# A change to a kernel

A Trainium2 kernel in raw Bass. Each change is traced through the code before it is run; then its result is given, and at the end why.

## The inputs

The reference program's inputs, by name, type and shape:

~~~text
x: float32 [12500, 64]
src: int32 [212500]
dst: int32 [212500]
edge_attr_32: float32 [212500, 32]
edge_type_200: int32 [212500]
L0_gnn_r: float32 [200, 64]
L0_gnn_W: float32 [64, 64]
L1_gnn_W1: float32 [64, 160]
L1_gnn_b1: float32 [64]
L1_gnn_W2: float32 [64, 64]
L1_gnn_b2: float32 [64]
L1_gnn_w_ih: float32 [192, 64]
L1_gnn_w_hh: float32 [192, 64]
L1_gnn_b_ih: float32 [192]
L1_gnn_b_hh: float32 [192]
L2_gnn_W1: float32 [64, 128]
L2_gnn_b1: float32 [128]
L2_gnn_W2: float32 [128, 64]
L2_gnn_b2: float32 [64]
L2_gnn_eps: float32 [1]
L3_gnn_W_l: float32 [64, 64]
L3_gnn_b_l: float32 [64]
L3_gnn_W_r: float32 [64, 64]
~~~

## The kernel

This version passes the check below. Parts that the changes do not touch are left out, as marked.

~~~python
from contextlib import ExitStack
import concourse.bass as bass
from concourse import mybir
ALU = mybir.AluOpType
ACT = mybir.ActivationFunctionType
AX_X = mybir.AxisListType.X
F32 = mybir.dt.float32
BF16 = mybir.dt.bfloat16
I32 = mybir.dt.int32
P = 128
N_NODES = 12500
N_EDGES = 212500
F = 64
EDGE_F = 32
HID = 128
J = 104
NP = J * P
JG = 4
GN = JG * P
# ... lines 20 to 22 left out
K = 8
ST = K * P
SUPERS = -(-N_EDGES // ST)
SUPERS += SUPERS % 2
HALF = SUPERS // 2
TILES = SUPERS * K
EP = TILES * P
PAD_NODE = N_NODES
JU = -(-(PAD_NODE + 1) // P)
# ... lines 32 to 34 left out
GT = 4
SPAN_GROUPS = GT * P
SPAN_ROWS = SHARE * SPAN_GROUPS
SPANS = -(-(-(-(EP + (SHARE - 1) * JU * P) // SPAN_ROWS)) // 4) * 4
SORTED_ROWS = SPANS * SPAN_ROWS
FILLS = 16
FILL_ROWS = SORTED_ROWS // (FILLS * P)
PACK2 = 2 * P
PACK = 2 * P
W = 80
ENDS = W + EDGE_F + 1
BASE_MAX = NP - P
EPS = 1e-5
# ... lines 48 to 53 stand in the diff
assert SPAN_GROUPS * SPANS * SHARE >= EP + (SHARE - 1) * JU * P and JU * P <= NP
assert SUPERS % RING == 0 and SPANS % RING == 0 and 0 < LAST_TILES <= K
assert GROUPS % 2 == 0 and J % CHUNKS == 0 and PAD_NODE + P <= NP <= PACK * W and HALF <= P
def need(eng, sem, value):
    if not (isinstance(value, int) and value <= 0):
        eng.wait_ge(sem, value)
def first_then_loop(eng, n):
    yield 0
    with eng.Fori(1, n) as i:
        yield i
def first_loop_last(eng, n):
    yield 0
    with eng.Fori(1, n - 1) as i:
        yield i
    yield n - 1
def tiles_of(s):
    return LAST_TILES if isinstance(s, int) and s == SUPERS - 1 else K
def gnn_kernel(nc, x_in, src_steps, src_rows, src_cols, dst_cols, edge_t, w0bd, w1ab, w1c, w2x, wihx, whx,
               w21, b21, w22, b22, eps_in, wl3, wr3b, out):
    with ExitStack() as ctx:
        def sb(c, name, shape, dt=F32):
            return c.enter_context(nc.sbuf_tensor(name, shape, dt))
        def psum(c, name, shape, dt=F32):
            return c.enter_context(nc.psum_tensor(name, shape, dt))
        def lasting_sem(name):
            return ctx.enter_context(nc.semaphore(name))
        stage_sems = []
        def sem(name):
            stage_sems.append(nc.alloc_semaphore(name=name))
            return stage_sems[-1]
# ... lines 84 to 94 left out
        lo_tab = nc.dram_tensor("lo_tab", [SUPERS + 1, ST], BF16).ap()
# ... lines 96 to 99 left out
        h_nm = sb(ctx, "h_nm", [P, J, F])
        acc_t = sb(ctx, "acc_t", [P, NP])
        dstf = sb(ctx, "dstf", [P, TILES + K])
# ... lines 103 to 105 left out
        base_all = sb(ctx, "base_all", [P, SUPERS + 1])
        meta = sb(ctx, "meta", [1, SUPERS], I32)
        meta_lag = sb(ctx, "meta_lag", [1, SUPERS], I32)
        cumx = sb(ctx, "cumx", [1, SUPERS], I32)
        ident = sb(ctx, "ident", [P, P])
        identb = sb(ctx, "identb", [P, P], BF16)
        iotab = sb(ctx, "iotab", [P, P], BF16)
        pidx = sb(ctx, "pidx", [P, 1])
# ... lines 114 to 128 left out
        def hold(eng, semaphore, value):
            if not (isinstance(value, int) and value <= 0):
                eng.wait_ge(semaphore, value)
                eng.sem_inc(passed, 1)
        sent = [lasting_sem(f"sent{r}") for r in range(RING)]
        idx = sb(ctx, "idx", [P, RING, K], I32)
# ... lines 135 to 141 left out
        class Norm:
# ... lines 143 to 159 left out
            def variance(self, dve, c):
# ... lines 161 to 164 left out
                dve.tensor_scalar(st[:, 3, cc], st[:, 2, cc], 1.0 / F, EPS, ALU.mult, ALU.add).then_inc(var_ready, 1)
            def rescale(self, dve, c):
# ... lines 167 to 170 left out
                dve.scalar_tensor_tensor(out=h_nm[:, cc, :], in0=h_nm[:, cc, :], scalar=0.0,
                                         in1=st[:, 1, cc, None].to_broadcast([P, width, F]), op0=ALU.max,
                                         op1=ALU.mult).then_inc(normed, 1)
# ... lines 174 to 184 left out
            def store(self, sp, table):
                for c, cc in enumerate(self.chunks):
                    sp.wait_ge(normed, self.chunks_before + c + 1)
                    sp.dma_start(by_node(table)[:, cc, :], h_nm[:, cc, :]).then_inc(table_stored, 16)
# ... lines 189 to 194 left out
        with ExitStack() as ph:
# ... lines 196 to 231 left out
            src_in, dst_in, x_loaded, w_loaded, biases_in = (
                sem("src_in"), sem("dst_in"), sem("x_loaded"), sem("w_loaded"), sem("biases_in"))
            iotas, zeros_ready, zeroed, idents = sem("iotas"), sem("zeros_ready"), sem("zeroed"), sem("idents")
            prep, fill_cleared, rows_in, rows_masked, lo_rows_ready, lo_stored, shares, shares_summed = (
                sem(n) for n in ("prep", "fill_cleared", "rows_in", "rows_masked", "lo_rows_ready", "lo_stored", "shares",
                                 "shares_summed"))
            ranges_ready, ranges_turned, range_cols, ranges_spread = (
                sem("ranges_ready"), sem("ranges_turned"), sem("range_cols"), sem("ranges_spread"))
            los, his, counted = sem("los"), sem("his"), sem("counted")
            zero_ready, his_coded, deg_ready, deg_rooted = (
                sem("zero_ready"), sem("his_coded"), sem("deg_ready"), sem("deg_rooted"))
            srcf_ready, dstf_ready, tails_set, pool_coded = (
                sem("srcf_ready"), sem("dstf_ready"), sem("tails_set"), sem("pool_coded"))
            b2_negated, gate_folded, gate_kept = sem("b2_negated"), sem("gate_folded"), sem("gate_kept")
            summed, mean_ready, x_centered, x_squared, x_rooted, rstd_ready, x_scaled = (
                sem("summed"), sem("mean_ready"), sem("x_centered"), sem("x_squared"), sem("x_rooted"), sem("rstd_ready"),
                sem("x_scaled"))
            dinv_ready, dinv_turned = sem("dinv_ready"), sem("dinv_turned")
            def stretch(eng, low, high):
                if low == 0:
                    yield 0
                    low = 1
                with eng.Fori(low, high) as i:
                    yield i
            with nc.Block() as block:
                @block.sync
                def _(sp):
# ... lines 259 to 268 left out
                    sp.dma_start(lo_tab[SUPERS:SUPERS + 1, :], rows_lo[0:1, 0, :]).then_inc(lo_stored, 16)
                    for c, end in enumerate(ends):
                        cc = slice(ends[c - 1] if c else 0, end)
                        sp.wait_ge(x_scaled, end)
                        sp.dma_start(by_node(u_tab)[:, cc, :], h_nm[:, cc, :]).then_inc(table_stored, 16)
# ... lines 274 to 342 left out
                def _(dve):
# ... lines 344 to 357 left out
                    def one_hots(low, high):
                        for i in stretch(dve, low, high):
                            for b in range(2):
                                u = 2 * i + b
                                tiles = bass.ds(u * UT, UT)
                                hold(dve, counted, u - 1)
                                dve.tensor_tensor(one_lo[:, b, :, :, :], iota_k[:, None, :, :].to_broadcast([P, K, P, 2]),
                                                  src_lo[:, tiles].rearrange("p (q k) -> p q k", k=2)[:, :, None, :]
                                                  .to_broadcast([P, K, P, 2]), ALU.is_equal).then_inc(los, 1)
                                dve.tensor_tensor(one_hi[:, b, :, :, :], iota_k[:, None, 0:JU, :].to_broadcast([P, K, JU, 2]),
                                                  hi_b[:, tiles].rearrange("p (q k) -> p q k", k=2)[:, :, None, :]
                                                  .to_broadcast([P, K, JU, 2]), ALU.is_equal).then_inc(his, 1)
# ... lines 370 to 510 left out
        def window_parts_of(s, eng, table=meta):
            word = eng.value_load(table[0:1, bass.ds(s, 1)], min_val=0, max_val=BASE_MAX * PACK + PACK - 1)
            return word // PACK, word % PACK
        def window_parts(i, b, eng, table=meta):
# ... lines 515 to 521 left out
        with ExitStack() as ph:
            rel = sb(ph, "rel", [P, 2, K])
# ... lines 524 to 547 left out
            win_x, rel_f, rel_ready, dst_spread, hot_ready, consts_set = (
# ... lines 549 to 798 left out
        with ExitStack() as ph:
# ... lines 800 to 803 left out
            hot = sb(ph, "hot0", [P, RING, GT, P])
# ... lines 805 to 815 left out
            ps_seg = psum(ph, "ps_seg0", [P, RING, 4, P])
            ps_iota = psum(ph, "ps_iota0", [P, 4, P])
            ps_base = psum(ph, "ps_base0", [P, 4 * P])
            landed = [sem(f"s0_landed{r}") for r in range(RING)]
            hot_ready = [sem(f"s0_hot_ready{b}") for b in range(2)]
# ... lines 821 to 829 left out
            with nc.Block() as block:
# ... lines 831 to 853 left out
                def _(dve):
                    def one_hots(r, base):
                        return dve.scalar_tensor_tensor(
                            out=hot[:, r, :, :], in0=ps_iota[:, 0:1, :].to_broadcast([P, GT, P]), scalar=base,
                            in1=kept_nodes[:, r, :, None].to_broadcast([P, GT, P]), op0=ALU.add, op1=ALU.is_equal)
# ... lines 859 to 882 left out
                    def add_pairs(i, r, s):
# ... lines 884 to 887 left out
                        if r % 2 == 0:
                            hold(dve, nodes_kept, s + 1)
                            one_hots(r, span_base[:, bass.ds(s, 1)]).then_inc(hot_ready[0], 1)
                    dve.tensor_copy(ps_iota[:, 0, :], iotab[:, :]).then_inc(iota_set, 1)
                    dve.memset(one_row[:, :], 1.0).then_inc(one_set, 1)
                    dve.memset(heads[:, SPANS:SPANS + 1], float(PAD_NODE)).then_inc(tail_set, 1)
                    dve.tensor_copy(iota_a[:, :], iotab[:, :]).then_inc(iota_set, 1)
                    dve.wait_ge(iota_set, 1)
                    dve.wait_ge(tail_set, 1)
                    dve.wait_ge(heads_in, 16)
                    dve.tensor_tensor(more_r[:, 0, :], heads[:, 1:SPANS + 1], heads[:, 0:SPANS],
                                      ALU.subtract).then_inc(meta_step, 1)
                    dve.wait_ge(meta_step, 1)
                    dve.tensor_scalar(more_r[:, 1, :], more_r[:, 0, :], 7, None, ALU.arith_shift_right).then_inc(meta_step, 1)
# ... lines 902 to 904 left out
                    dve.scalar_tensor_tensor(out=span_meta[:, :], in0=heads[:, 0:SPANS], scalar=float(PACK2),
                                             in1=head_rows[:, 0, :], op0=ALU.mult, op1=ALU.add).then_inc(meta_step, 1)
# ... lines 907 to 909 left out
                    dve.tensor_tensor(more_r[:, 0, :], head_rows[:, 1, :], head_rows[:, 0, :],
                                      ALU.subtract).then_inc(meta_step, 1)
# ... lines 912 to 925 left out
                def _(act):
                    act.wait_ge(iota_set, 2)
                    act.wait_ge(base_kept, 1)
                    for i in first_then_loop(act, SPAN_TURNS):
                        for r in range(RING):
# ... lines 931 to 933 left out
                            nc.scalar.activation(kept_nodes[:, r, :], landed_rows[:, r, :, 0, F],
                                                 ACT.Copy).then_inc(nodes_kept, 1)
# ... lines 936 to 950 left out
                            nc.scalar.activation(hot[:, r, :, :], off_sq[:, :, :], ACT.Relu, bias=1.0,
                                                 scale=-1.0).then_inc(hot_ready[1], 1)
                @block.tensor
                def _(pe):
# ... lines 955 to 959 left out
                    def further_products(b, s):
# ... lines 961 to 967 left out
                        pe.sem_inc(seg_past, 1)
# ... lines 969 to 986 left out
        with ExitStack() as ph:
# ... lines 988 to 997 left out
            out_ready, upd_ready, x_updated = (sem(f"n0_{n}") for n in ("out_ready", "upd_ready", "x_updated"))
            turned, turned_copied, ab_done, ab_copied = (
                sem(f"n0_{n}") for n in ("turned", "turned_copied", "ab_done", "ab_copied"))
            ab_out = [sem(f"n0_ab_out{b}") for b in range(3)]
            def chunk_of(g):
                return sum(g >= e for e in ends)
            with nc.Block() as block:
                @block.sync
                def _(sp):
                    load_first_indices(sp)
                    for g in range(GROUPS):
                        sp.wait_ge(ab_copied, g + 1)
                        for end, tab in enumerate((a_tab, b_tab)):
                            rows_of = tab[g * GN:(g + 1) * GN, :].rearrange("(j p) f -> p j f", p=P)
                            sp.dma_start(rows_of, ab[:, g % 3, end, :, :]).then_inc(ab_out[g % 3], 16)
# ... lines 1013 to 1015 left out
                def _(pool):
                    for g in range(GROUPS):
                        cols = slice(g * JG, (g + 1) * JG)
# ... lines 1019 to 1022 left out
                def _(dve):
                    for g in range(GROUPS):
# ... lines 1025 to 1027 left out
                        dve.tensor_tensor(upd[:, g % 3, :, :], ps_out[:, g % AB, 0:JG, :],
                                          dinv[:, g * JG:(g + 1) * JG, None].to_broadcast([P, JG, F]),
                                          ALU.mult).then_inc(upd_ready, 1)
                        for c, end in enumerate(ends[:-1]):
                            if g == end:
                                dve.wait_ge(x_updated, end)
                                norm.center(dve, c)
                            if g == end + 1:
                                norm.variance(dve, c)
                            if g == end + 3:
# ... lines 1038 to 1043 left out
                def _(pe):
# ... lines 1045 to 1052 left out
                    def turn_h(g):
# ... lines 1054 to 1056 left out
                        for q in range(2):
                            j = g * JG + 2 * q
                            last = pe.transpose(ps_ht[:, g % AB, q, :],
                                                h_nm[:, j:j + 2, :].rearrange("p a f -> p (a f)"), ident[:, :])
# ... lines 1061 to 1077 left out
                def _(act):
                    def keep_h(g):
# ... lines 1080 to 1082 left out
                        nc.scalar.activation(h_t[:, g % AB, :, :], ps_ht[:, g % AB, 0:2, :],
                                             ACT.Copy).then_inc(turned_copied, 1)
                    def keep_ends(g):
# ... lines 1086 to 1088 left out
                        nc.scalar.activation(ab[:, g % 3, :, :, :].rearrange("p e (q c) f -> p q e (c f)", c=2),
                                             ps_ab[:, g % AB, :, :].rearrange("p q (e m) -> p q e m", e=2),
                                             ACT.Copy).then_inc(ab_copied, 1)
                    for t in range(GROUPS + LAG + 2):
                        if LAG <= t < GROUPS + LAG:
                            keep_h(t - LAG)
                        if t >= LAG + 2:
                            keep_ends(t - LAG - 2)
                        for c, end in enumerate(ends[:-1]):
                            if t == end + 1:
                                norm.square(act, c)
                            if t == end + 3:
                                norm.root(act, c)
                        if t == GROUPS:
# ... lines 1103 to 1122 stand in the diff
        end_stage()
        with ExitStack() as ph:
            ends_of = sb(ph, "ends_of", [ENDS, RING, K, P])
            ends_w = sb(ph, "ends_w", [ENDS, RING, F])
            a_rows = sb(ph, "a_rows", [P, RING, K, F])
            pre = sb(ph, "pre", [P, 2, K, F])
            rel = sb(ph, "rel1", [P, 2, K])
# ... lines 1130 to 1132 left out
            hot = sb(ph, "hot1", [P, 2, K, W])
            act_rows = sb(ph, "act_rows", [P, 2, K, F + 1])
            ps_dst = psum(ph, "ps_dst1", [P, K, P])
            ps_pre = psum(ph, "ps_pre", [P, 2, K, F])
            ps_seg = psum(ph, "ps_seg1", [P, 2, 4, P])
            ps_iota = psum(ph, "ps_iota1", [P, 4, P])
            win_in, edge_in, landed = ([sem(f"l1_{n}{r}") for r in range(RING)] for n in ("win_in", "edge_in", "landed"))
            edge_w_in = sem("l1_edge_w_in")
            iota_set, cleared, ones_ready, win_x, rel_f, rel_ready, dst_spread, hot_t_ready, hot_ready = (
                sem(f"l1_{n}") for n in ("iota_set", "cleared", "ones_ready", "win_x", "rel_f", "rel_ready", "dst_spread",
                                         "hot_t_ready", "hot_ready"))
            relx_ready, dstx_spread, hotx_ready, prex_done, segx_hot, segx_done = (
                sem(f"l1_{n}") for n in ("relx_ready", "dstx_spread", "hotx_ready", "prex_done", "segx_hot", "segx_done"))
            pre_main, pre_done, pre_added, act_ready, seg_main, acc_done = (
                sem(f"l1_{n}") for n in ("pre_main", "pre_done", "pre_added", "act_ready", "seg_main", "acc_done"))
            with nc.Block() as block:
                @block.sync
                def _(sp):
                    for i in first_then_loop(sp, TURNS):
                        for r in range(RING):
                            s = RING * i + r
                            base, more = window_parts_of(s, sp)
                            if not isinstance(i, int):
                                hold(sp, landed[r], LANDED * i)
# ... lines 1157 to 1159 left out
                            sp.dma_start(ends_of[W:ENDS, r, :, :].rearrange("p k e -> p (k e)"), edge_t[:, bass.ds(s * ST, ST)]).then_inc(edge_in[r], 16)
                            sp.dma_start(ends_w[0:W, r, :], b_tab[bass.ds(base, W), :]).then_inc(win_in[r], 16)
                            with sp.If(more > 0):
                                seen = before(sp, s)
                                with sp.Fori(0, more) as w:
                                    hold(sp, pre_main, s + 1)
                                    hold(sp, prex_done, seen + w + 1)
                                    sp.dma_start(ends_w[0:W, r, :],
                                                 b_tab[bass.ds(further(sp, base, w), W), :]).then_inc(win_x, 16)
                                    hold(sp, win_x, (seen + w + 1) * 16)
                @block.gpsimd
                def _(pool):
                    gather_rows(pool, 1, a_tab, a_rows, landed, pre_added)
                @block.vector
                def _(dve):
                    def one_hots(b, offsets):
                        return dve.tensor_tensor(hot[:, b, :, :], ps_iota[:, 0:1, 0:W].to_broadcast([P, K, W]),
                                                 offsets[:, :, None].to_broadcast([P, K, W]), ALU.is_equal)
                    dve.tensor_copy(ps_iota[:, 0, :], iotab[:, :]).then_inc(iota_set, 1)
# ... lines 1179 to 1181 left out
                    dve.wait_ge(iota_set, 1)
                    dve.wait_ge(cleared, 2)
                    def relate(b, s):
                        need(dve, dst_spread, s - 1)
                        need(dve, hot_ready, s - 1)
                        dve.tensor_scalar(rel[:, b, :], dstf[:, bass.ds(s * K, K)], base_all[:, bass.ds(s, 1)], -1.0,
                                          ALU.subtract, ALU.max).then_inc(rel_f, 1)
                        dve.wait_ge(rel_f, s + 1)
                        dve.tensor_scalar(relb[:, b, :], rel[:, b, :], float(P), None, ALU.min).then_inc(rel_ready, 1)
                    def accumulate(b, s, base):
                        cols = acc_t[0:F + 1, bass.ds(base, W)]
                        need(dve, acc_done, s)
                        dve.wait_ge(seg_main, s + 1)
                        dve.tensor_tensor(cols, cols, ps_seg[0:F + 1, b, 0, 0:W], ALU.add).then_inc(acc_done, 1)
                    def further_sums(b, s):
                        base, more = window_parts_of(s, dve)
                        with dve.If(more > 0):
                            seen = before(dve, s)
                            hold(dve, acc_done, s + 1)
                            dve.tensor_copy(relx[:, :], rel[:, b, :])
                            dve.drain()
                            with dve.Fori(0, more) as w:
                                hold(dve, segx_done, seen + w + 1)
                                dve.tensor_scalar(relx[:, :], relx[:, :], -float(W), None, ALU.add)
                                dve.drain()
                                one_hots(b, relx).then_inc(segx_hot, 1)
                                hold(dve, segx_done, seen + w + 2)
                                far = acc_t[0:F + 1, bass.ds(further(dve, base, w), W)]
# ... lines 1210 to 1212 left out
                    for i in first_loop_last(dve, TURNS):
                        for r in range(RING):
# ... lines 1215 to 1219 left out
                            dve.tensor_scalar(ends_of[0:W, r, :, :], ps_dst[0:W, :, :], pidx[0:W, 0:1], None,
                                              ALU.is_equal).then_inc(hot_t_ready, 1)
                            need(dve, pre_done, s)
                            dve.wait_ge(rel_f, s + 1)
                            one_hots(b, rel[:, b, :]).then_inc(hot_ready, 1)
                            if not (isinstance(s, int) and s == 0):
                                accumulate(1 - b, s - 1, last_base)
                            with dve.If(more > 0):
# ... lines 1228 to 1231 left out
                                with dve.If(own_more > 0):
# ... lines 1233 to 1235 left out
                                    with dve.Fori(0, own_more) as w:
# ... lines 1237 to 1244 left out
                                        dve.tensor_scalar(ends_of[0:W, r, :, :], ps_dst[0:W, :, :], pidx[0:W, 0:1], None,
                                                          ALU.is_equal).then_inc(hotx_ready, 1)
# ... lines 1247 to 1251 left out
                            dve.wait_ge(landed[r], LANDED * i + 16 * tiles_of(s))
# ... lines 1253 to 1258 left out
                def _(pe):
                    def spread(b, s):
                        need(pe, hot_t_ready, s)
                        pe.wait_ge(rel_ready, s + 1)
# ... lines 1263 to 1266 left out
                    def sum_by_node(b, s):
                        need(pe, acc_done, s - 1)
                        pe.wait_ge(hot_ready, s + 1)
# ... lines 1270 to 1285 left out
                    for started in (dstx_spread, prex_done, segx_done):
                        pe.sem_inc(started, 1)
# ... lines 1288 to 1329 left out
                def _(act):
                    for r in range(RING):
                        act.dma_start(ends_w[W:ENDS, r, :], w1c).then_inc(edge_w_in, 16)
# ... lines 1333 to 1340 left out
        with ExitStack() as ph:
# ... lines 1342 to 1354 left out
            cnt_out, cnt_back, cnt_turned, cnt_copied, cnt_max = (
                sem(f"n2_{n}") for n in ("cnt_out", "cnt_back", "cnt_turned", "cnt_copied", "cnt_max"))
            h_turned, h_t_ready, g_done, rz_ready, rh, pre_n, n_ready, d1, d2, d3, x_done = (
                sem(f"n2_{n}") for n in ("h_turned", "h_t_ready", "g_done", "rz_ready", "rh", "pre_n", "n_ready", "d1",
                                         "d2", "d3", "x_done"))
            with nc.Block() as block:
# ... lines 1361 to 1395 left out
                def _(act):
                    def keep_turned(g):
# ... lines 1398 to 1400 left out
                        nc.scalar.activation(h_t[:, g % HBUF, :, :], ps_ht[:, g % HBUF, 0:2, :],
                                             ACT.Copy).then_inc(h_t_ready, 1)
# ... lines 1403 to 1410 left out
                    for g in range(GROUPS):
# ... lines 1412 to 1420 left out
                        for c, end in enumerate(ends[:-1]):
                            if g == end + 1:
                                norm.square(act, c)
                            if g == end + 3:
# ... lines 1425 to 1430 left out
                    nc.scalar.activation(cnt_n[:, :], ps_ht[:, 0, 2, 0:J], ACT.Copy).then_inc(cnt_copied, 1)
                @block.gpsimd
                def _(pool):
                    for g in range(GROUPS):
                        cols = slice(g * JG, (g + 1) * JG)
# ... lines 1436 to 1439 left out
                        pool.tensor_tensor(mix[:, b, :, :], h_nm[:, cols, :], new[:, b, :, :], ALU.subtract).then_inc(d1, 1)
                        pool.wait_ge(d1, g + 1)
                        pool.tensor_tensor(mix[:, b, :, :], mix[:, b, :, :], rz[:, b, :, F:2 * F], ALU.mult).then_inc(d2, 1)
# ... lines 1443 to 1445 left out
                def _(dve):
                    def update(g):
                        cols = slice(g * JG, (g + 1) * JG)
# ... lines 1449 to 1451 left out
                    for g in range(GROUPS):
# ... lines 1453 to 1456 left out
                        dve.tensor_tensor(cand[:, b, :, :], rz[:, b, :, 0:F], ps_g[:, b, :, 2 * F:3 * F],
                                          ALU.mult).then_inc(rh, 1)
# ... lines 1459 to 1463 left out
                        for c, end in enumerate(ends[:-1]):
                            if g == end + 1:
                                dve.wait_ge(x_done, end)
                                norm.center(dve, c)
                            if g == end + 2:
                                norm.variance(dve, c)
                            if g == end + 4:
# ... lines 1471 to 1475 left out
                    norm.rescale(dve, CHUNKS - 2)
                    norm.variance(dve, CHUNKS - 1)
                    norm.rescale(dve, CHUNKS - 1)
                    dve.wait_ge(cnt_copied, 1)
                    dve.tensor_scalar(rcnt[:, :], cnt_n[:, :], -1.0, 1.0, ALU.add, ALU.max).then_inc(cnt_max, 1)
                    dve.wait_ge(cnt_max, 1)
                    dve.reciprocal(rcnt[:, :], rcnt[:, :]).then_inc(cnt_max, 1)
# ... lines 1483 to 1490 stand in the diff
                ps_pair = psum(ph, f"ps_pair{layer}", [F, 4 * P])
                if layer == 2:
                    ps_bias = psum(ph, "ps_bias2", [P, 8, F])
                    bias_set, pair_staged, pair_turned, pair_added, bias_added = (
                        sem(f"l2_{n}") for n in ("bias_set", "pair_staged", "pair_turned", "pair_added", "bias_added"))
                if layer == 3:
                    h_pair_t = sb(ph, "h_pair_t3", [F + 1, 2 * P])
                    ps_own = psum(ph, "ps_own3", [P, 8, F])
# ... lines 1499 to 1504 stand in the diff
                                                   "seg_done", "acc_done", "segx_hot", "segx_done"))
# ... lines 1506 to 1521 stand in the diff
                            dve.wait_ge(bias_set, 1)
                        def add_own(i):
                            pair = bass.ds(2 * i, 2)
                            hold(dve, bias_added, i)
                            dve.tensor_tensor(x_nm[:, pair, :], x_nm[:, pair, :],
                                              ps_bias[:, 0:1, :].to_broadcast([P, 2, F]), ALU.add).then_inc(bias_added, 1)
                            own = acc_t[0:F, bass.ds(i * 2 * P, 2 * P)]
                            hold(dve, acc_done, RING * i + 3)
                            hold(dve, pair_added, i)
                            hold(dve, pair_turned, i + 1)
# ... lines 1532 to 1553 stand in the diff
                                hold(dve, acc_done, s)
                                hold(dve, seg_main, s + 1)
                                dve.tensor_tensor(cols, cols, ps_seg[0:F, b, 0, 0:W], ALU.add).then_inc(acc_done, 1)
                                with dve.If(more > 0):
                                    seen = before(dve, s)
# ... lines 1559 to 1574 stand in the diff
                                                     ACT.Copy).then_inc(pair_staged, 1)
# ... lines 1576 to 1581 stand in the diff
                                nc.scalar.activation(h_pair[:, :, :], h_nm[:, pair, :], ACT.Copy).then_inc(pair_staged, 1)
                                if isinstance(i, int):
                                    act.wait_ge(table_stored, 16 * CHUNKS * layer)
                                hold(act, pair_turned, i + 1)
                                hold(act, own_done, i)
                                nc.scalar.activation(h_pair_t[0:F, :], ps_pair[:, 0:2 * P],
                                                     ACT.Copy).then_inc(pair_t_ready, 1)
                                hold(act, own_done, i + 1)
                                nc.scalar.activation(h_nm[:, pair, :], ps_own[:, 0:2, :], ACT.Copy).then_inc(own_kept, 1)
                    @block.tensor
                    def _(pe):
                        def turn_pair(i):
                            hold(pe, pair_staged, i + 1)
                            hold(pe, pair_added if layer == 2 else pair_t_ready, i)
# ... lines 1596 to 1601 stand in the diff
                            for c in range(2):
                                last = pe.matmul(ps_own[:, c, :], h_pair_t[:, c * P:(c + 1) * P], wr3_sb[:, :],
                                                 start=True, stop=True)
                            last.then_inc(own_done, 1)
                        if layer == 3:
                            pe.wait_ge(ones_set, 1)
                        for i in first_loop_last(pe, TURNS):
                            for r in range(RING):
                                if r == 1:
                                    turn_pair(i)
                                if layer == 3 and r == 3:
                                    own_terms(i)
                                s = RING * i + r
# ... lines 1615 to 1625 stand in the diff
                                    seen = before(pe, s)
# ... lines 1627 to 1633 stand in the diff
        end_stage()
        edge_sums(2, h2_tab)
        end_stage()
        with ExitStack() as ph:
            HB = 3
            ends = (8, 16, 23, GROUPS)
            norm = Norm(ph, 3, smalls_before=8 * CHUNKS, bounds=[0] + [e * JG for e in ends])
            hid = sb(ph, "hid", [HID, HB, GN])
            ps_hid = psum(ph, "ps_hid", [HID, HB, GN])
            ps_out = psum(ph, "ps_out6", [P, 3, 8, F])
            hid_done, hid_ready, out_ready, x_done = (
                sem(f"n3_{n}") for n in ("hid_done", "hid_ready", "out_ready", "x_done"))
            with nc.Block() as block:
# ... lines 1647 to 1666 left out
                def _(act):
                    for g in range(GROUPS):
# ... lines 1669 to 1673 left out
                        for c, end in enumerate(ends[:-1]):
                            if g == end + 2:
                                norm.square(act, c)
                            if g == end + 4:
# ... lines 1678 to 1682 left out
                def _(dve):
                    for g in range(GROUPS):
                        cols = slice(g * JG, (g + 1) * JG)
# ... lines 1686 to 1688 left out
                        for c, end in enumerate(ends[:-1]):
                            if g == end:
                                dve.wait_ge(x_done, end)
                                norm.center(dve, c)
                            if g == end + 2:
                                norm.variance(dve, c)
                            if g == end + 4:
# ... lines 1696 to 1708 left out
        with ExitStack() as ph:
# ... lines 1710 to 1714 left out
            ps_l = psum(ph, "ps_l", [P, 4, GB, 2 * F])
            l_done, meaned, summed, x_done, stored = (
                sem(f"n4_{n}") for n in ("l_done", "meaned", "summed", "x_done", "stored"))
            with nc.Block() as block:
# ... lines 1719 to 1729 left out
                def _(dve):
# ... lines 1731 to 1735 left out
                    for g in range(NG):
# ... lines 1737 to 1740 left out
                        dve.tensor_tensor(lin[:, g % LIN, :, :], ps_l[:, g % 4, :, 0:F],
                                          rcnt[:, cols, None].to_broadcast([P, GB, F]), ALU.mult).then_inc(meaned, 1)
# ... lines 1743 to 1753 left out
                def _(sp):
                    first = 0
                    for end in ends:
                        cc = slice(first * GB, end * GB)
                        sp.wait_ge(x_done, end)
# ... lines 1759 to 1827 left out
~~~

## The check

Each version is built for the chip and then run in the instruction-level simulator with its race detector on. The run must end, and the outputs must be finite and agree with the reference within bounds. A version can fail by a data race, a semaphore race, a deadlock, NaN or inf, wrong values, a read of memory that it has not written, or a refusal by the build. The simulator fills memory that was never written with NaN and refuses most reads of bytes that still belong to an earlier tile.

## Change 1, to the kernel above

~~~diff
--- before.py
+++ after.py
@@ -48,6 +48,9 @@
 RING = 4
 TURNS = SUPERS // RING
 LANDED = 16 * K
+FOUND_R, FOUND_K = 2, K - 1
+FOUND_PARTS = 7
+FOUND_W = JU // FOUND_PARTS
 LAST_TILES = -(-N_EDGES // P) - (SUPERS - 1) * K
 assert ENDS <= P and W % 16 == 0 and all((y * (1024 // (W // 16) + 1)) >> 10 == 16 * y // W for y in range(NP // 16))
 assert SORTED_ROWS % (FILLS * P) == 0 and FILL_ROWS * ROW <= NP - 3 * ST and SUPERS * F == NP and SORTED_ROWS < 1 << 24
@@ -1103,20 +1106,27 @@
                             norm.square(act, CHUNKS - 1)
                         if t == GROUPS + 2:
                             norm.root(act, CHUNKS - 1)
-        def load_indices(sp, landed):
-            with sp.Fori(1, TURNS) as i:
+        def load_indices(sp, landed, load_codes):
+            load_codes(1)
+            for i in first_loop_last(sp, TURNS):
+                if isinstance(i, int) and i == 0:
+                    continue
+                if not isinstance(i, int):
+                    load_codes(i + 1)
                 for r in range(RING):
                     s = RING * i + r
-                    hold(sp, landed[r], LANDED * i)
+                    hold(sp, landed[r], (LANDED - 16) * i + 16 if r == FOUND_R else LANDED * i)
                     sp.dma_start(idx[:, r, :], src_steps[bass.ds(s, 1), :, :].rearrange("s p k -> p (s k)")
                                  ).then_inc(idx_in[r], 16)
-        def gather_rows(pool, layer, table, dest, landed, used):
+        def gather_rows(pool, layer, table, dest, landed, used, found=()):
             for i in first_loop_last(pool, TURNS):
                 for r in range(RING):
                     s = RING * i + r
                     hold(pool, used, s - RING + 1)
                     hold(pool, idx_in[r], 16 * TURNS * (layer - 1) + 16 * i + 16)
                     for k in range(tiles_of(s)):
+                        if (r, k) in found and not (isinstance(i, int) and i == 0):
+                            continue
                         pool.indirect_dma_start(
                             dest[:, r, k, :], None, table[:, :],
                             bass.IndirectOffsetOnAxis(ap=idx[:, r, k:k + 1], axis=0)).then_inc(landed[r], 16)
@@ -1483,8 +1493,8 @@
         def edge_sums(layer, table):
             with ExitStack() as ph:
                 rows_of = sb(ph, f"h_rows{layer}", [P, RING, K, F])
-                rel = sb(ph, f"rel{layer}", [P, K])
-                hot = sb(ph, f"hot{layer}", [P, 2, K, W])
+                rel = sb(ph, f"rel{layer}", [P, RING, K])
+                hot = sb(ph, f"hot{layer}", [P, RING, K, W])
                 ps_seg = psum(ph, f"ps_seg{layer}", [P, 2, 4, P])
                 ps_iota = psum(ph, f"ps_iota{layer}", [P, 4, P])
                 h_pair = sb(ph, f"h_pair{layer}", [P, 2, F])
@@ -1499,6 +1509,30 @@
                     ones_set, pair_staged, pair_turned, pair_t_ready, own_done, own_kept = (
                         sem(f"l3_{n}") for n in ("ones_set", "pair_staged", "pair_turned", "pair_t_ready", "own_done",
                                                  "own_kept"))
+                codes_i = sb(ph, f"codes_i{layer}", [P, 3, P], I32)
+                codes_f = sb(ph, f"codes_f{layer}", [P, 3, P])
+                window_of = sb(ph, f"window_of{layer}", [P, P], BF16)
+                window_no = sb(ph, f"window_no{layer}", [P, JU, 2], BF16)
+                node_hot = sb(ph, f"node_hot{layer}", [P, 2, FOUND_W, P], BF16)
+                h_parts = sb(ph, f"h_parts{layer}", [P, JU, 3 * F], BF16)
+                h_rest = sb(ph, f"h_rest{layer}", [P, -(-JU // 4), F])
+                ps_found = psum(ph, f"ps_found{layer}", [P, 512])
+                codes_in, codes_step, codes_placed, parts_high, parts_step, nodes_ready, nodes_used, found_done, found_kept = (
+                    sem(f"l{layer}_{n}") for n in ("codes_in", "codes_step", "codes_placed", "parts_high", "parts_step",
+                                                   "nodes_ready", "nodes_used", "found_done", "found_kept"))
+                part_bounds = [JU * g // 4 for g in range(5)]
+                def split_in(i, r):
+                    return (2 * r, 2 * r + 1) if isinstance(i, int) and i == 0 and r < 2 else ()
+                def found_in(i, r):
+                    if isinstance(i, int) and i == TURNS - 1:
+                        return ()
+                    if isinstance(i, int) and i == 0:
+                        return ((), (), (0, 1, 2, 3), (4, 5, 6))[r]
+                    return ((0, 1), (2, 3), (4, 5), (6,))[r]
+                def high_parts(act):
+                    for g in range(4):
+                        js = slice(part_bounds[g], part_bounds[g + 1])
+                        nc.scalar.activation(h_parts[:, js, 0:F], h_nm[:, js, :], ACT.Copy).then_inc(parts_high, 1)
                 landed = [sem(f"l{layer}_landed{r}") for r in range(RING)]
                 cleared, iota_set, rel_ready, hot_ready, seg_main, seg_done, acc_done, segx_hot, segx_done = (
                     sem(f"l{layer}_{n}") for n in ("cleared", "iota_set", "rel_ready", "hot_ready", "seg_main",
@@ -1506,16 +1540,64 @@
                 with nc.Block() as block:
                     @block.sync
                     def _(sp):
-                        load_indices(sp, landed)
+                        codes_of = src_rows.rearrange("c h e -> (c h) e")
+                        def load_codes(i):
+                            hold(sp, codes_placed, i - 1)
+                            at = bass.ds(nc.s_assert_within(RING * i + FOUND_R, 0, SUPERS - 1,
+                                                            skip_runtime_bounds_check_because="turns end with the last step")
+                                         if not isinstance(i, int) else RING * i + FOUND_R, 1)
+                            sp.dma_start(codes_i[:, 0, :], codes_of[at, FOUND_K * P:(FOUND_K + 1) * P].to_broadcast([P, P])
+                                         ).then_inc(codes_in, 16)
+                        load_indices(sp, landed, load_codes)
                     @block.gpsimd
                     def _(pool):
                         pool.wait_ge(table_stored, 16 * CHUNKS * layer)
-                        gather_rows(pool, layer, table, rows_of, landed, seg_done)
+                        gather_rows(pool, layer, table, rows_of, landed, seg_done, ((FOUND_R, FOUND_K),))
                     @block.vector
                     def _(dve):
-                        def one_hots(b, offsets):
-                            return dve.tensor_tensor(hot[:, b, :, :], ps_iota[:, 0:1, 0:W].to_broadcast([P, K, W]),
-                                                     offsets[:, :, None].to_broadcast([P, K, W]), ALU.is_equal)
+                        def one_hots(r):
+                            return dve.tensor_tensor(hot[:, r, :, :], ps_iota[:, 0:1, 0:W].to_broadcast([P, K, W]),
+                                                     rel[:, r, :, None].to_broadcast([P, K, W]), ALU.is_equal)
+                        def split_parts(g):
+                            js = slice(part_bounds[g], part_bounds[g + 1])
+                            rest = h_rest[:, 0:js.stop - js.start, :]
+                            high, mid, low = (h_parts[:, js, c * F:(c + 1) * F] for c in range(3))
+                            dve.wait_ge(parts_high, g + 1)
+                            need(dve, parts_step, 3 * g)
+                            dve.tensor_tensor(mid, h_nm[:, js, :], high, ALU.subtract).then_inc(parts_step, 1)
+                            dve.tensor_tensor(rest, h_nm[:, js, :], high, ALU.subtract).then_inc(parts_step, 1)
+                            dve.wait_ge(parts_step, 3 * g + 2)
+                            dve.tensor_tensor(low, rest, mid, ALU.subtract).then_inc(parts_step, 1)
+                        def place_codes(i):
+                            hold(dve, codes_in, 16 * i + 16)
+                            hold(dve, nodes_ready, FOUND_PARTS * i)
+                            dve.tensor_scalar(codes_i[:, 1, :], codes_i[:, 0, :], P - 1, None,
+                                              ALU.bitwise_and).then_inc(codes_step, 1)
+                            dve.tensor_scalar(codes_i[:, 2, :], codes_i[:, 0, :], 7, None,
+                                              ALU.arith_shift_right).then_inc(codes_step, 1)
+                            hold(dve, codes_step, 5 * i + 2)
+                            dve.tensor_copy(codes_f[:, 0:2, :], codes_i[:, 1:3, :]).then_inc(codes_step, 1)
+                            hold(dve, codes_step, 5 * i + 3)
+                            dve.tensor_scalar(codes_f[:, 2, :], codes_f[:, 0, :], pidx[:, 0:1], None,
+                                              ALU.is_equal).then_inc(codes_step, 1)
+                            hold(dve, codes_step, 5 * i + 4)
+                            dve.scalar_tensor_tensor(out=window_of[:, :], in0=codes_f[:, 1, :], scalar=1.0,
+                                                     in1=codes_f[:, 2, :], op0=ALU.add, op1=ALU.mult).then_inc(codes_step, 1)
+                            hold(dve, codes_step, 5 * i + 5)
+                            dve.sem_inc(codes_placed, 1)
+                        def node_columns(i, c):
+                            hold(dve, nodes_used, FOUND_PARTS * i + max(0, c - 1))
+                            dve.tensor_tensor(
+                                node_hot[:, c % 2, :, :].rearrange("p w (e k) -> p w e k", k=2),
+                                window_no[:, c * FOUND_W:(c + 1) * FOUND_W, None, :].to_broadcast([P, FOUND_W, P // 2, 2]),
+                                window_of.rearrange("p (e k) -> p e k", k=2)[:, None, :, :]
+                                .to_broadcast([P, FOUND_W, P // 2, 2]), ALU.is_equal).then_inc(nodes_ready, 1)
+                        def hot_columns(r, s):
+                            dve.tensor_scalar(rel[:, r, :], dstf[:, bass.ds(s * K, K)], base_all[:, bass.ds(s, 1)],
+                                              None, ALU.subtract).then_inc(rel_ready, 1)
+                            hold(dve, seg_done, s - RING + 1)
+                            hold(dve, rel_ready, s + 1)
+                            one_hots(r).then_inc(hot_ready, 1)
                         dve.tensor_copy(ps_iota[:, 0, :], iotab[:, :]).then_inc(iota_set, 1)
                         if layer == 2:
                             dve.tensor_copy(ps_bias[:, 0, :], b22_sb[:, :]).then_inc(bias_set, 1)
@@ -1532,22 +1614,30 @@
                             dve.scalar_tensor_tensor(out=own, in0=ps_pair[:, 0:2 * P], scalar=eps1[0:F, 0:1], in1=own,
                                                      op0=ALU.mult, op1=ALU.add).then_inc(pair_added, 1)
                             dve.wait_ge(pair_added, i + 1)
+                        dve.tensor_scalar(window_no[:, :, :], iotab[:, 0:JU, None].to_broadcast([P, JU, 2]), 1.0, None,
+                                          ALU.add).then_inc(iota_set, 1)
                         if layer == 3:
                             dve.memset(h_pair_t[F:F + 1, :], 1.0).then_inc(ones_set, 1)
                         dve.memset(acc_t[:, :], 0.0).then_inc(cleared, 1)
-                        dve.wait_ge(iota_set, 1)
+                        dve.wait_ge(iota_set, 2)
                         dve.wait_ge(cleared, 1)
-                        for i in first_then_loop(dve, TURNS):
+                        hot_columns(0, 0)
+                        for i in first_loop_last(dve, TURNS):
                             for r in range(RING):
                                 s = RING * i + r
                                 b = r % 2
+                                for g in split_in(i, r):
+                                    split_parts(g)
+                                for c in found_in(i, r):
+                                    if c == 0:
+                                        if isinstance(i, int):
+                                            dve.wait_ge(parts_step, 12)
+                                        place_codes(i)
+                                    node_columns(i, c)
                                 base, more = window_parts_of(s, dve)
-                                hold(dve, hot_ready, s)
-                                dve.tensor_scalar(rel[:, :], dstf[:, bass.ds(s * K, K)], base_all[:, bass.ds(s, 1)],
-                                                  None, ALU.subtract).then_inc(rel_ready, 1)
-                                hold(dve, seg_done, s - 1)
-                                hold(dve, rel_ready, s + 1)
-                                one_hots(b, rel).then_inc(hot_ready, 1)
+                                hold(dve, hot_ready, s + 1)
+                                if not (isinstance(s, int) and s == SUPERS - 1):
+                                    hot_columns((r + 1) % RING, s + 1)
                                 if layer == 2 and r == 3:
                                     add_own(i)
                                 cols = acc_t[0:F, bass.ds(base, W)]
@@ -1559,16 +1649,23 @@
                                     hold(dve, acc_done, s + 1)
                                     hold(dve, hot_ready, s + 1)
                                     with dve.Fori(0, more) as w:
-                                        dve.tensor_scalar(rel[:, :], rel[:, :], -float(W), None, ALU.add)
+                                        dve.tensor_scalar(rel[:, r, :], rel[:, r, :], -float(W), None, ALU.add)
                                         dve.drain()
-                                        one_hots(b, rel).then_inc(segx_hot, 1)
+                                        one_hots(r).then_inc(segx_hot, 1)
                                         hold(dve, segx_done, seen + w + 1)
                                         far = acc_t[0:F, bass.ds(further(dve, base, w), W)]
                                         dve.tensor_tensor(far, far, ps_seg[0:F, b, 0, 0:W], ALU.add)
                                         dve.drain()
+                                if FOUND_PARTS - 1 in found_in(i, r):
+                                    hold(dve, found_done, i + 1)
+                                    hold(dve, seg_done, RING * i + FOUND_R + 1)
+                                    dve.tensor_reduce(rows_of[:, FOUND_R, FOUND_K, :],
+                                                      ps_found[:, 0:3 * F].rearrange("p (c f) -> p f c", c=3), AX_X,
+                                                      ALU.add).then_inc(found_kept, 1)
                     if layer == 2:
                         @block.scalar
                         def _(act):
+                            high_parts(act)
                             for i in first_then_loop(act, TURNS):
                                 hold(act, pair_turned, i)
                                 nc.scalar.activation(h_pair[:, :, :], h_nm[:, bass.ds(2 * i, 2), :],
@@ -1576,6 +1673,7 @@
                     if layer == 3:
                         @block.scalar
                         def _(act):
+                            high_parts(act)
                             for i in first_then_loop(act, TURNS):
                                 pair = bass.ds(2 * i, 2)
                                 hold(act, pair_turned, i)
@@ -1596,6 +1694,18 @@
                             for c in range(2):
                                 last = pe.transpose(ps_pair[:, c * P:(c + 1) * P], h_pair[:, c, :], ident[:, :])
                             last.then_inc(pair_turned, 1)
+                        def find_rows(i, c):
+                            hold(pe, nodes_ready, FOUND_PARTS * i + c + 1)
+                            if c == 0:
+                                hold(pe, found_kept, i)
+                            for w in range(FOUND_W):
+                                j = c * FOUND_W + w
+                                last = pe.matmul(ps_found[:, 0:3 * F], node_hot[:, c % 2, w, :], h_parts[:, j, :],
+                                                 start=(j == 0), stop=(j == JU - 1))
+                            last.then_inc(nodes_used, 1)
+                            if c == FOUND_PARTS - 1:
+                                hold(pe, nodes_used, FOUND_PARTS * i + FOUND_PARTS)
+                                pe.sem_inc(found_done, 1)
                         def own_terms(i):
                             hold(pe, pair_t_ready, i + 1)
                             hold(pe, own_kept, i)
@@ -1615,11 +1725,17 @@
                                 b = r % 2
                                 word = pe.value_load(meta[0:1, bass.ds(s, 1)], min_val=0, max_val=BASE_MAX * PACK + PACK - 1)
                                 more = word % PACK
+                                for c in found_in(i, r):
+                                    find_rows(i, c)
                                 pe.wait_ge(hot_ready, s + 1)
                                 need(pe, acc_done, s - 1)
-                                pe.wait_ge(landed[r], LANDED * i + 16 * tiles_of(s))
+                                if r == FOUND_R:
+                                    hold(pe, found_kept, i)
+                                    pe.wait_ge(landed[r], (LANDED - 16) * i + LANDED)
+                                else:
+                                    pe.wait_ge(landed[r], LANDED * i + 16 * tiles_of(s))
                                 for k in range(K):
-                                    last = pe.matmul(ps_seg[0:F, b, 0, 0:W], rows_of[:, r, k, :], hot[:, b, k, :],
+                                    last = pe.matmul(ps_seg[0:F, b, 0, 0:W], rows_of[:, r, k, :], hot[:, r, k, :],
                                                      start=(k == 0), stop=(k == K - 1))
                                 last.then_inc(seg_main, 1)
                                 with pe.If(more > 0):
@@ -1627,7 +1743,7 @@
                                     with pe.Fori(0, more) as w:
                                         hold(pe, segx_hot, seen + w + 1)
                                         for k in range(K):
-                                            last = pe.matmul(ps_seg[0:F, b, 0, 0:W], rows_of[:, r, k, :], hot[:, b, k, :],
+                                            last = pe.matmul(ps_seg[0:F, b, 0, 0:W], rows_of[:, r, k, :], hot[:, r, k, :],
                                                              start=(k == 0), stop=(k == K - 1))
                                         last.then_inc(segx_done, 1)
                                 pe.drain().then_inc(seg_done, 1)
~~~

### Trace

1. The hunks, in order.
 - Constants: FOUND_R=2, FOUND_K=7, FOUND_PARTS=7, FOUND_W=JU//7.
 - `load_indices` gains `load_codes`, peels turns 0 and last, and changes the wait on `landed[2]`. `gather_rows` gains `found`, which skips tile (2,7) after turn 0.
 - `edge_sums`: `rel` and `hot` grow to RING slots. New are `codes_i`, `codes_f`, `window_of`, `window_no`, `node_hot`, `h_parts`, `h_rest`, PSUM `ps_found`, and nine semaphores.
 - SP loads codes. DVE gains `split_parts`, `place_codes`, `node_columns`, `hot_columns` and a final `tensor_reduce`. ACT gains `high_parts`. PE gains `find_rows` and changed `landed[2]` waits.

2. Numbers. 212500/1024 rounds up to 208, so SUPERS=208 and TURNS=52. JU=ceil(12501/128)=98 and FOUND_W=14, so 7·14=98 covers every window. LAST_TILES=1661−1656=5. LANDED=128.

3. Does `landed[2]` count right? Turn 0 gathers 8 tiles (128), and each later turn 7 (112), so turn i ends at 112i+128. PE waits `(LANDED - 16) * i + LANDED`, which is the same. SP before turn i waits 112i+16 = 112(i−1)+128. At i=51 step 206 has K tiles, so 7 gathers; r=3 keeps 128·51+80. Pool's turn i+1 gather for r=2 holds `seg_done` at 4i+3, after PE's wait in turn i, so counts of two turns do not mix.

4. Code loads. SP issues `load_codes(1)`, then `load_codes(i+1)` for i=1..50: 51 loads. DVE places i=0..50, and `found_in` is empty in turn 51. Load 2 waits `codes_placed` 1, raised after `codes_step` 5, so the reads of `codes_i[:, 0, :]` are complete and one load is in flight on `codes_in`. The largest row is 4·51+2=206, columns 896 to 1023, edges below 212500. The layout of `src_rows` stands in left-out lines; the split `(c h) e` fits HALF=104 rows of ST.

5. Could SP stall pool? At turn i, SP waits `codes_placed` i before loading indices. DVE raises that in turn i−1 (turn 0: r=2; middle: r=0), which needs only gathers of turns up to i−1. Those indices are already loaded, so no cycle forms.

6. Is the one-hot right? `codes & 127` gives the partition and `>> 7` the window. `window_of` is (window+1) where the partition matches, else 0; `window_no` is 1..98 and never 0, all exact in BF16. The matmul has K=128 nodes, M=128 edges, N=192, summed over 98 windows with start at j=0 and stop at j=97. Its output row e matches `idx[:, r, k:k + 1]` per partition. `high`, `mid`, `low` are successive BF16 remainders, and the FP32 reduce over c=3 restores the value closely.

7. `h_parts` producers. ACT writes `high` in four chunks with bounds 0,24,49,73,98. DVE waits `parts_high` g+1, and `need(dve, parts_step, 3 * g)` protects `h_rest`, whose 25 windows fit the largest chunk. `low` waits 3g+2. In turn 0, r=2, `parts_step` 12 is awaited before `place_codes`, so PE's `nodes_ready` 1 covers all parts.

8. In layer 3 ACT overwrites `h_nm[:, pair, :]`. Can that run before DVE's split reads it? The write holds `own_done` 1. PE gives that at r=3 of turn 0, after `find_rows(0, 0)` at r=2, which waited `nodes_ready` 1, itself after `parts_step` 12. All split reads therefore precede the first overwrite.

9. `node_hot` has two slots and seven parts, an odd number. Turn i, c=0 holds `nodes_used` 7i, so the previous c=6 (slot 0) and c=5 (slot 1) are finished; c=1 needs no more. c=2 holds 7i+1, c=6 holds 7i+5. In turn 0 DVE makes c=0..3 at r=2: c=2 needs PE at r=2. PE gets there with `hot_ready` from steps 0 and 1, which DVE has passed. In the middle, c=4 at r=2 needs 7i+3, given by PE at r=1. `place_codes` holds `nodes_ready` 7i before replacing `window_of`.

10. Early one-hots. At step s DVE prepares s+1 in slot (s+1)%4 and holds `seg_done` at s−2, so step s−3 has left that slot. `rel` of the slot was last read by the one-hots of s−3, whose completion was held; an extra window's rebuild is followed by `segx_done`. At s=3 the next step 4 waits `seg_done` 1. At s=207 nothing is prepared.

11. The removed `hold(dve, seg_done, s - 1)` and the earlier `hot_ready`: could PE write `ps_seg[b]` for s while DVE reads it for the extra windows of s−2? `hot_ready` s+1 is raised by DVE in step s−1, after the extra sums of s−2 and their drain. PE waits for it and for `acc_done` s−1, and the two slots are separate banks. The extra windows rewrite `hot[:, r]` after `seg_main` s+1, so PE's main reads are done.

12. The reduce writes `rows_of[:, 2, 7, :]` after `found_done` i+1 and `seg_done` 4i+3. PE's reads of step 4i+2 are then finished, and turn 0's gather of that tile with them. Pool writes only tiles 0..6. PE holds `found_kept` i before step 4i+2 and before restarting `ps_found`; 51 reduces meet the last wait of 51. `found_done` is a sequencer increment, but PE first holds `nodes_used` 7i+7, the completion of the last matmul, as the Trainium skill on PSUM asks. DVE and PE are never on that bank together.

13. Legality. `ps_found` is one bank; layer 2 uses 2+1+1+1+1=6 of 8, and layer 3 replaces `ps_bias` with `ps_own`. DVE writes to SBUF in BF16 are permitted, the reduce takes one PSUM input, and all DVE inputs start at partition 0. The DMA does not cast if `src_rows` is int32, as its later masking suggests. `iota_set` reaches 2 by two DVE increments before the wait.

14. Space. The stage holds 8192 (rows) + 128 + 10240 (hot) + 512 + 3072 (codes) + 648 + 7168 + 37632 (parts) + 6400 = 73992 bytes per partition, plus small layer-3 tensors. The visible lasting tensors with `x_nm` come to roughly 118000, against about 212992 usable by the Trainium skill on SBUF. Other lasting tensors are left out, so the total cannot be formed; about 20 KB remains for them.

15. Weighing. No wait is found unmet and no access unordered. The riskiest new access is the reduce into `rows_of[:, FOUND_R, FOUND_K, :]`, closed by `hold(dve, seg_done, RING * i + FOUND_R + 1)` and PE's `hold(pe, found_kept, i)`. What remains open is the unseen space total and the layout of `src_rows`. The forecast is a pass.

Verdict before the run: it passes the check (chance of passing: 79 in 100).

### Result

The version passed the check. It also gave the right result on a Trainium2 chip.

## Why change 1 passed

A near version read memory that it had not written, or went out of bounds:

~~~text
OOBError: RegAP byte_offset=863744 out of bounds for memref src_rows with byte size max_offset=851968
~~~

From that version to this one:

~~~diff
--- before.py
+++ after.py
@@ -1109,6 +1109,9 @@
         def load_indices(sp, landed, load_codes):
             load_codes(1)
-            with sp.Fori(1, TURNS) as i:
-                load_codes(i + 1)
+            for i in first_loop_last(sp, TURNS):
+                if isinstance(i, int) and i == 0:
+                    continue
+                if not isinstance(i, int):
+                    load_codes(i + 1)
                 for r in range(RING):
                     s = RING * i + r
~~~

The easiest break is the look-ahead load. Each trip of `load_indices` fetches codes for the following turn, so the last turn has nothing to fetch. `if not isinstance(i, int):` before `load_codes(i + 1)` lets only the loop's turns 1 to 50 load, while `first_loop_last` yields 51 as a plain int that still loads indices. With `load_codes(1)` that makes 51 loads, for turns 1 to 51. DVE places 51 times, and the largest row is 4·51+2 = 206 of 208.

The near version ran `sp.Fori(1, TURNS)` and called `load_codes(i + 1)` in turn 51 too. That asks for turn 52, row 4·52+2 = 210. With 1024 four-byte codes a row, its start is 210·4096 + 896·4 = 863744, exactly the message's `byte_offset`. The limit 851968 is 208·4096.

The `s_assert_within` bound of `SUPERS - 1` skips its runtime check, so it did not stop this access; the simulator did. The deciding rule, that a read must stay inside `src_rows`, comes from the message. What the near version does on a chip: not run.

The trace in hindsight. The forecast was right. Step 4 decided it: it counts `load_codes(i+1)` for i=1..50 and finds the largest row 206; the near version's further load, of row 210, is the one that went out of bounds. Step 15 ranked the reduce into `rows_of` as riskiest, whereas the near version's fault lay in the load of step 4. Step 4's layout of `src_rows` and step 13's int32 rested on left-out lines; the message's 851968 = 208·1024·4 bytes agrees with both. Step 14 could form no space total and took `x_nm` without its declaration; the accepted build settles that the space suffices.

To carry over. When a loop gains a load for its next turn, compute the row and byte offset of the last trip's load against the tensor's size, and match the number of loads to the consumer's count; a bounds assertion whose runtime check is skipped does not keep the access inside.
